# A change to a kernel

A Trainium2 kernel in raw Bass. Each change is traced through the code before it is run; then its result is given, and at the end why.

## The inputs

The reference program's inputs, by name, type and shape:

~~~text
L0_attn_u: float32 [8, 512, 128]
L0_attn_dt: float32 [64]
L0_attn_A: float32 [64]
L0_attn_Bmat: float32 [128, 64]
L0_attn_C: float32 [64, 128]
L0_attn_D: float32 [128]
L0_attn_norm_w: float32 [128]
L0_ffn_w_red: float32 [128, 16]
L0_ffn_wg: float32 [8, 16]
L0_ffn_W1: float32 [8, 128, 256]
L0_ffn_b1: float32 [8, 256]
L0_ffn_W2: float32 [8, 256, 128]
L0_ffn_b2: float32 [8, 128]
L0_c: float32 [8, 128]
L0_wmod: float32 [128, 768]
L1_attn_Wq: float32 [1024, 128]
L1_attn_Wk: float32 [1024, 128]
L1_attn_Wv: float32 [1024, 128]
L1_attn_Wlr: float32 [32, 128]
L1_attn_Wbeta: float32 [32, 128]
L1_attn_Wo: float32 [128, 1024]
L1_attn_W_in_init: float32 [1, 64, 16, 64]
L1_attn_W_out_init: float32 [1, 64, 16, 64]
L1_ffn_Wg: float32 [128, 8]
L1_ffn_W1: float32 [8, 128, 512]
L1_ffn_b1: float32 [8, 512]
L1_ffn_W2: float32 [8, 512, 128]
L1_ffn_b2: float32 [8, 128]
L1_c: float32 [8, 128]
L1_wmod: float32 [128, 768]
~~~

## The kernel

This version passes the check below. Parts that the changes do not touch are left out, as marked.

~~~python
from contextlib import ExitStack
import concourse.bass as bass
from concourse import mybir
ALU = mybir.AluOpType
ACT = mybir.ActivationFunctionType
AX_X = mybir.AxisListType.X
F32 = mybir.dt.float32
BF16 = mybir.dt.bfloat16
I32 = mybir.dt.int32
ds = bass.ds
P = 128
B, L, C = 8, 512, 128
BP = B // 2
CH = 64
NC = L // CH
T = BP * NC
TU = T - BP
TZ = TU + BP // 2
W8 = NC * C
S = 64
# ... lines 21 to 24 left out
H, D = 16, 64
HP = H // 2
HD = H * D
TILES0 = T + E
GRP = 4
ACT_TILES = 5
AHEAD = 6
# ... lines 32 to 36 left out
        self.eng, self.sem, self.base, self.k = eng, sem, 0, 0
    def link(self, ins):
        ins.then_inc(self.sem, 1)
        self.k += 1
        self.eng.wait_ge(self.sem, self.base + self.k)
# ... lines 42 to 51 left out
def program(nc, A):
    ctx = ExitStack()
    with ctx:
        def sb(name, shape, dt=F32):
            return ctx.enter_context(nc.sbuf_tensor(name, shape, dt))
        def sem(name):
            return ctx.enter_context(nc.semaphore(name))
        x_sb = sb("x_sb", [P, T * C])
        mod = [sb(f"mod{l}", [P, BP * 6 * C]) for l in range(2)]
        ident = sb("ident", [P, P])
        ones_f = sb("ones_f", [P, P])
        hT = sb("hT", [P, (T + 1) * P])
# ... lines 64 to 67 left out
        before, before_own, all_ones, own_ones, first_half = (masks[:, n * P:(n + 1) * P] for n in range(5))
# ... lines 69 to 74 left out
        arena = sb("arena", [P, 31744])
# ... lines 76 to 79 left out
        ln_eps, rms_eps = small[:, 96:97], small[:, 97:98]
        dt2, a2, dts, decay = (small[:, 98 + n:99 + n] for n in range(4))
        dt_terms = small[:, 102:106]
        mod_cols = [small[:, 448 + 32 * l:480 + 32 * l] for l in range(2)]
        psum = ctx.enter_context(nc.psum_tensor("psum", [P, 4096], F32))
        ps = [psum[:, 1024 * i:1024 * (i + 1)] for i in (0, 2, 1, 3)]
# ... lines 86 to 117 left out
        mx, m2, slot_f, tile_f, row_f, score, e_sum, n_tiles, t_end, t_start = (route[:, 32 * n:32 * n + 32] for n in range(10))
# ... lines 119 to 144 left out
        group_stats, group_mv, group_rstd, group_bias = (small[:, a:b] for a, b in ((0, 24), (24, 32), (32, 36), (36, 40)))
# ... lines 146 to 148 left out
        qk = [view(2048 * u, 2048) for u in range(2)]
        th = [view(4096 + 1024 * u, 1024) for u in range(2)]
# ... lines 151 to 160 left out
        group_x, t_tok = view(22528, BP * C), view(23040, BP * 64)
# ... lines 162 to 167 left out
        s_sum, junk = small[:, 416:432], small[:, 432:433]
# ... lines 169 to 175 left out
        consts_made, dve_step, pool_step = sem("consts_made"), sem("dve_step"), sem("pool_step")
# ... lines 177 to 184 left out
        a1_w, wlb_in = sem("a1_w"), sem("wlb_in")
        group_taken, group_measured, group_var, group_std, group_rated, group_normed, group_turned, group_hT, group_tok, group_tanh, group_summed, group_rates = (
            sem("group_" + n) for n in ("taken", "measured", "var", "std", "rated", "normed", "turned", "hT", "tok", "tanh", "summed", "rates"))
        own_set, group_scored, group_gated = sem("own_set"), sem("group_scored"), sem("group_gated")
        pe_z, pe_a, pe_vt, pe_kt, pe_pv, pe_pq, pe_pk, pe_pt, pe_ow, pe_wt, pe_gout, pe_y, pe_gin = (
            sem("pe_" + n) for n in ("z", "a", "vt", "kt", "pv", "pq", "pk", "pt", "ow", "wt", "gout", "y", "gin"))
        w_set, eye_set = sem("w_set"), sem("eye_set")
        z_maxed, z_added, mean_step, am_done = (sem(n) for n in ("z_maxed", "z_added", "mean_step", "am_done"))
        z_centered, z_summed, pk_norm, pq_norm, silu_q, silu_k, g_done, wout_new, y_scaled, win_new = (
            sem(n) for n in ("z_centered", "z_summed", "pk_norm", "pq_norm", "silu_q", "silu_k", "g_done", "wout_new", "y_scaled", "win_new"))
        z_exp, vT_out, tanh_q, tanh_k, vtok_out, ktok_out, ptok_out, oT_out, woutT_out = (
            sem(n) for n in ("z_exp", "vT_out", "tanh_q", "tanh_k", "vtok_out", "ktok_out", "ptok_out", "oT_out", "woutT_out"))
        v_scaled, k_scaled, wout_dec, win_dec, x_added = (sem(n) for n in ("v_scaled", "k_scaled", "wout_dec", "win_dec", "x_added"))
        h_stored = [sem(f"h_stored{u}") for u in range(2)]
        lg_mm, lg_out, ex_done, oh_done, cnt_done, rhs_ready, ids_mm, gw = (
            sem(n) for n in ("lg_mm", "lg_out", "ex_done", "oh_done", "cnt_done", "rhs_ready", "ids_mm", "gw"))
        f0_w, f1_b = sem("f0_w"), sem("f1_b")
        slots_in = [sem(f"slots_in{e}") for e in range(AHEAD)]
        y_zeroed, y_sum, weights_made, x_final = (
            sem(n) for n in ("y_zeroed", "y_sum", "weights_made", "x_final"))
        y_scattered = [sem(f"y_scattered{u}") for u in range(2)]
        y_in = [sem(f"y_in{bp}") for bp in range(BP)]
        gathered = [sem(f"gathered{u}") for u in range(2)]
        x_turned, xg_ready, h_mm, hb_ready, hg_ready, w1_chosen, o_mm, o_ready = (
# ... lines 209 to 214 stand in the diff
        out_sem = sem("out_sem")
        y_half = [(y_in[0], 16), (fr_measured[0], BP + 16), (y_in[1], 16), (fr_rates[0], BP + 16),
                  (y_in[2], 16), (fr_normed[0], BP + 16), (y_in[3], 16), (fr_normed_too[0], BP + 16)]
        block = ctx.enter_context(nc.Block())
# ... lines 219 to 222 left out
        def over_tiles(ap, n=NC):
            return ap.unsqueeze(1).to_broadcast([P, n, C])
# ... lines 225 to 227 left out
        def after(eng, sem, n):
            if n > 0:
                eng.wait_ge(sem, n)
# ... lines 231 to 236 left out
        def first_out(bp):
            return ps[2 - bp // 2 * 2][:, bp % 2 * 512:bp % 2 * 512 + P]
# ... lines 239 to 241 left out
        def o_bank(t):
            return ps[0] if t < TU else ps[(t + 1) % 2]
        def oT_buffer(t):
# ... lines 245 to 250 stand in the diff
        def second_rows(c):
            rows = hT[:, 0:T * P].rearrange("p (b t c) -> p b t c", b=BP, t=NC)[:, :, c, :]
            m = mod[1][:, :].rearrange("p (b j c) -> p b j c", j=6, c=C)
# ... lines 254 to 262 left out
        def _(sp):
            col = lambda v: v.rearrange("(a b) -> a b", b=1)
            row = lambda v: v.rearrange("(a b) -> a b", a=1)
            def load_x(bp):
                for be in range(2):
                    sp.dma_start(x_sb[be * CH:(be + 1) * CH, bp * W8:(bp + 1) * W8].rearrange("p (t c) -> p t c", c=C),
                                 A["L0_attn_u"][2 * bp + be].rearrange("(t p) c -> p t c", p=CH)).then_inc(x_in[bp], 16)
# ... lines 270 to 377 left out
        def _(pool):
# ... lines 379 to 445 left out
                return bass.IndirectOffsetOnAxis(ap=table[:, n:n + 1], axis=0)
            def gather_back(n):
                c, bp = divmod(n, BP)
# ... lines 449 to 455 stand in the diff
            for g in range(TILES0 // GRP):
                u = g % 2
                after(pool, gathered[u], g // 2 * (16 * GRP))
                after(pool, x_turned, g - 3)
                apart(pool)
                for t in range(GRP):
                    pool.indirect_dma_start(gx[g % 4][:, t * C:(t + 1) * C], None, h_dram[0][:, :], rows_of(ids_i, g * GRP + t),
                                            bounds_check=B * L - 1, oob_is_err=False).then_inc(gathered[u], 16)
            pool.wait_ge(mod_out, 2 * BP + 2)
# ... lines 465 to 473 stand in the diff
                pool.tensor_tensor(w4, w4, d4.unsqueeze(3).to_broadcast([P, 2, HP, D]), ALU.mult).then_inc(done, 1)
            def decay_out(t):
                pool.wait_ge(pe_ow, t + 1)
                after(pool, wout_new, t - 3)
                decay(w_out, 1, t, wout_dec)
            def decay_in(t):
                pool.wait_ge(pe_z, 2 * t + 2)
                after(pool, win_new, t - 3)
                decay(w_in, 0, t, win_dec)
            def rate(x, k, t, done):
                x3 = x.rearrange("r (h d) -> r h d", d=D)
                pool.tensor_tensor(x3, x3, lr[:, tile_of(t) * 32 + k * H:tile_of(t) * 32 + k * H + H].unsqueeze(2).to_broadcast([P, H, D]),
                                   ALU.mult).then_inc(done, 1)
            def scale_v(t):
                pool.wait_ge(vtok_out, t + 1)
                pool.wait_ge(group_rates, t // BP + 1)
                rate(v_tok[t % 2], 1, t, v_scaled)
            def scale_k(t):
                pool.wait_ge(ktok_out, t + 1)
                pool.wait_ge(group_rates, t // BP + 1)
                rate(k_tok, 0, t, k_scaled)
            def normalise_p(t, k, done):
                pool.wait_ge(z_summed, t + 1 + (k if t == TZ - 1 else 0))
# ... lines 497 to 502 left out
                pool.tensor_tensor(z4, z4, r3.unsqueeze(3).to_broadcast([P, 8, 2, CH]), ALU.mult).then_inc(done, 1)
            def make_g(t):
                pool.wait_ge(am_done, t + 1)
                pool.tensor_tensor(g_tok, g_tok, p_tok, ALU.mult).then_inc(g_done, 1)
            def add_y(t):
                pool.wait_ge(y_scaled, t + 1)
                x = x_sb[:, tile_of(t) * C:(tile_of(t) + 1) * C]
                pool.tensor_tensor(x, x, y_gated, ALU.add).then_inc(x_added, 1)
            def group_gate(c):
                b3, x3, gates = group_tiles(c)
                pool.wait_ge(group_scored, c - 2)
                pool.tensor_tensor(b3, b3, gates, ALU.mult).then_inc(group_gated, 1)
            def group_add(c):
                b3, x3, gates = group_tiles(c)
                pool.wait_ge(group_gated, c - 2)
                pool.wait_ge(group_taken, c)
                pool.tensor_tensor(x3, x3, b3, ALU.add).then_inc(group_taken, 1)
            def second_scale(c):
                rows, scale, shift = second_rows(c)
                pool.wait_ge(n2_normed, BP + c + 1)
                pool.tensor_tensor(rows, rows, scale, ALU.mult).then_inc(n2_scaled, 1)
            def second_shift(c):
                rows, scale, shift = second_rows(c)
# ... lines 526 to 532 stand in the diff
                if i >= 0:
# ... lines 534 to 539 stand in the diff
                    make_g(i)
                if i >= 0:
                    decay_in(i)
                if i >= 0:
                    add_y(i)
                if (c := group_of(i, 12, 3)) is not None:
# ... lines 546 to 548 left out
                if (c := group_of(i, -11, 0, NC - 4)) is not None:
                    second_scale(c)
                if (c := group_of(i, -13, 0, NC - 4)) is not None:
# ... lines 552 to 555 left out
            normalise_p(TU, 0, pq_norm)
# ... lines 557 to 576 left out
            def fetch_rows(e):
                apart(pool)
                for t in range(2):
                    pool.indirect_dma_start(gx1[e][:, t * C:(t + 1) * C], None, h_dram[1][:, :], rows_of(ids_i, e + E * t),
                                            bounds_check=B * L - 1, oob_is_err=False).then_inc(slots_in[e % AHEAD], 16)
            def scatter_rows(e):
                pool.wait_ge(o_ready, TILES0 + 1 + e + 1)
                apart(pool)
                for t in range(2):
                    pool.indirect_dma_start(y_dram[:, :], rows_of(ids_i, e + (2 * E + E * t)), o1_st[e][:, t * C:(t + 1) * C], None,
                                            bounds_check=P + 2 * B * L - 1, oob_is_err=False).then_inc(y_scattered[e % 2], 16)
# ... lines 588 to 596 left out
        def _(act):
# ... lines 598 to 608 left out
            def norm(k, bp):
                act.wait_ge(fr_rates[k], bp + 1)
                after(act, fr_turned[k], bp - 1)
                for t in range(ACT_TILES):
                    n = bp * NC + t
                    last = act.activation(xn[k][bp % 2][:, t * C:(t + 1) * C], x_sb[:, n * C:(n + 1) * C], ACT.Identity,
                                          scale=rstd[:, n:n + 1], bias=sums[:, n:n + 1])
# ... lines 616 to 623 left out
            def first_hT(bp):
                act.wait_ge(cols_set, 1)
                act.wait_ge(fr_turned[0], bp + 1)
                for be in range(2):
                    b = 2 * bp + be
                    last = act.activation(hT[:, bp * W8 + be * L:bp * W8 + (be + 1) * L], ps[bp % 2][:, be * L:(be + 1) * L], ACT.Identity,
                                          scale=mod_cols[0][:, b:b + 1], bias=mod_cols[0][:, B + b:B + b + 1])
                last.then_inc(fr_hT[0], 1)
            def squares(bp):
                after(act, a0_up, bp)
                for be in range(2):
                    b = 2 * bp + be
                    last = act.activation(sq[:, be * L:(be + 1) * L], ps[bp % 2][:, be * L:(be + 1) * L], ACT.Square,
                                          scale=mod_cols[0][:, b:b + 1], bias=mod_cols[0][:, B + b:B + b + 1])
# ... lines 638 to 652 left out
            def second_hT(bp):
                act.wait_ge(fr_turned[1], bp + 1)
                for be in range(2):
                    b = 2 * bp + be
                    last = act.activation(hT[:, bp * W8:(bp + 1) * W8].rearrange("c (t e n) -> c e t n", e=2, n=CH)[:, be],
                                          ps[3 if bp == BP - 1 else 0][:, be * L:(be + 1) * L].rearrange("c (t n) -> c t n", n=CH), ACT.Identity,
                                          scale=mod_cols[0][:, 2 * B + b:2 * B + b + 1], bias=mod_cols[0][:, 3 * B + b:3 * B + b + 1])
# ... lines 660 to 735 left out
            def second_root(c):
                act.wait_ge(n2_var, BP + c + 1)
                act.activation(n2_rstd[c % 2], n2_mv[c % 2].rearrange("p (b k) -> p b k", k=2)[:, :, 1], ACT.Sqrt, bias=ln_eps).then_inc(n2_std, 1)
            def second_norm(c):
                act.wait_ge(n2_rated, BP + c + 1)
                act.wait_ge(pe_pv, min(4 * c + 4, TU))
                if c == NC - 1:
                    act.wait_ge(pe_pq, TZ)
                    act.wait_ge(pe_pk, TZ)
                for bp in range(BP):
                    t = bp * NC + c
                    last = act.activation(hT[:, t * P:(t + 1) * P], x_sb[:, t * C:(t + 1) * C], ACT.Identity,
                                          scale=n2_rstd[c % 2][:, bp:bp + 1], bias=n2_bias[c % 2][:, bp:bp + 1])
                last.then_inc(n2_normed, 1)
            def second_out(c):
# ... lines 751 to 761 stand in the diff
                    last = act.activation(group_x[:, bp * C:(bp + 1) * C], x_sb[:, t * C:(t + 1) * C], ACT.Identity,
                                          scale=group_rstd[:, bp:bp + 1], bias=group_bias[:, bp:bp + 1])
                last.then_inc(group_normed, 1)
            def group_hT_out(c):
                act.wait_ge(group_turned, c + BP)
                for b in range(B):
                    bp, be = divmod(b, 2)
                    at = (bp * NC + c) * P + be * CH
                    last = act.activation(hT[:, at:at + CH], ps[1][:, 512 + b * CH:512 + (b + 1) * CH], ACT.Identity,
                                          scale=mod_cols[1][:, b:b + 1], bias=mod_cols[1][:, B + b:B + b + 1])
                last.then_inc(group_hT, 1)
            def group_tanh_of(c):
                act.wait_ge(group_tok, c + 1)
                after(act, group_summed, c)
                act.activation(t_tok, ps[1 if c else 0][:, 512:768], ACT.Tanh, scale=0.5).then_inc(group_tanh, 1)
            def v_out(t):
                act.wait_ge(pe_pv, t + 1)
                after(act, pe_vt, t - 1)
                act.activation(vT[t % 2], ps[0], ACT.Copy).then_inc(vT_out, 1)
            def v_tok_out(t):
                act.wait_ge(pe_vt, t + 1)
                after(act, pe_gout, t - 1)
                act.activation(by_pairs(v_tok[t % 2]), by_halves(ps[1]), ACT.Copy).then_inc(vtok_out, 1)
            def q_tanh(t):
                act.wait_ge(pe_pq, t + 1)
                after(act, silu_q, t)
                act.activation(th[0], ps[1], ACT.Tanh, scale=0.5).then_inc(tanh_q, 1)
# ... lines 789 to 795 stand in the diff
                act.activation(z, z, ACT.Exp, scale=0.5).then_inc(z_exp, 1)
            def p_tok_out(t):
                act.wait_ge(pe_pt, t + 1)
# ... lines 799 to 801 left out
            def k_tok_out(t):
                act.wait_ge(pe_kt, t + 1)
                after(act, pe_gin, t)
                act.activation(by_pairs(k_tok), by_halves(ps[2]), ACT.Copy).then_inc(ktok_out, 1)
# ... lines 806 to 811 left out
                after(act, pe_a, t)
                act.activation(w_outT, ps[2], ACT.Copy).then_inc(woutT_out, 1)
            def oT_of(t):
# ... lines 815 to 860 stand in the diff
                    oT_of(i - 1)
                if 0 <= i - 1 < TU:
                    p_tok_out(i - 1)
                if 0 <= i - 1 < TU:
                    v_tok_out(i - 1)
                if (c := group_of(i, 7, 2)) is not None:
                    group_root(c)
                if (c := group_of(i, -9, 0, NC - 3)) is not None:
# ... lines 869 to 883 stand in the diff
                if i == TU:
# ... lines 885 to 892 stand in the diff
            exponentials(TU + 1, 1)
            second_root(NC - 2)
            oT_of(TU + 1)
# ... lines 896 to 904 left out
            act.activation(junk, ln_eps, ACT.Exp)
# ... lines 906 to 927 left out
        def _(dve):
# ... lines 929 to 1136 left out
            last = TILES0 // GRP - 1
# ... lines 1138 to 1145 left out
                    rows_out(g + 1, u)
                    add_bias2(g - 1, u, n)
            add_bias2(last - 1, 0, last // 2)
            add_bias2(last, 1, last // 2)
# ... lines 1150 to 1174 stand in the diff
            def group_rates_out(c):
                dve.wait_ge(group_summed, c + 1)
                sums_of = ps[1 if c else 0]
                dve.tensor_scalar(wd.rearrange("r (b t g) -> r b t g", b=BP, t=NC)[:, :, c, :],
                                  sums_of[:, 768:896].rearrange("r (b g) -> r b g", b=BP), BASE_WD * 0.5 / CH, BASE_WD * 0.5, ALU.mult, ALU.add)
                for k in range(2):
                    f = BASE_LR * (0.25, 0.5)[k]
                    last = dve.tensor_scalar(lr.rearrange("r (b t k h) -> r b t k h", b=BP, t=NC, k=2)[:, :, c, k, :],
                                             sums_of[:, 512:640].rearrange("r (b k h) -> r b k h", b=BP, k=2)[:, :, k, :],
                                             f / CH, f, ALU.mult, ALU.add)
                last.then_inc(group_rates, 1)
# ... lines 1186 to 1202 left out
            def second_rate(c):
                dve.wait_ge(n2_std, BP + c + 1)
                chain.link(dve.reciprocal(n2_rstd[c % 2], n2_rstd[c % 2]))
# ... lines 1206 to 1209 left out
            def q_silu(t):
                dve.wait_ge(tanh_q, t + 1)
                after(dve, pe_z, 2 * t - 2)
                dve.scalar_tensor_tensor(qk[t % 2][:, 0:1024], th[0], 1.0, ps[1], ALU.add, ALU.mult).then_inc(silu_q, 1)
            def k_silu(t):
# ... lines 1215 to 1221 stand in the diff
            def centre(t, jh):
                dve.wait_ge(z_maxed, 2 * t + jh + 1)
                after(dve, pe_pt, t - 1)
                after(dve, pe_ow, t - 1)
                dve.tensor_tensor(h3(zs[t % 2][:, jh * 1024:(jh + 1) * 1024]), h3(ps[2 + jh]),
                                  z_max[:, 16 * jh:16 * jh + 16].unsqueeze(2).to_broadcast([P, 16, CH]), ALU.subtract
                                  ).then_inc(z_centered, 1)
            def add_up(t, jh):
                dve.wait_ge(z_exp, 2 * t + jh + 1)
                dve.tensor_reduce(z_sum[t % 2][:, 16 * jh:16 * jh + 16], h3(zs[t % 2][:, jh * 1024:(jh + 1) * 1024]), AX_X, ALU.add
                                  ).then_inc(z_added, 1)
            def invert(t):
                dve.wait_ge(z_added, 2 * t + 2)
                after(dve, pk_norm, t - 1)
                after(dve, pq_norm, t - 1)
                dve.reciprocal(z_rec[t % 2], z_sum[t % 2]).then_inc(z_summed, 1)
            def invert_half(t, k):
                dve.wait_ge(z_added, 2 * t + k + 1)
                dve.wait_ge(pk_norm, t - 1)
                dve.wait_ge(pq_norm, t - 1)
                dve.reciprocal(z_rec[t % 2][:, 16 * k:16 * k + 16], z_sum[t % 2][:, 16 * k:16 * k + 16]).then_inc(z_summed, 1)
            def weigh(t):
                dve.wait_ge(pe_a, t + 1)
                dve.wait_ge(ptok_out, t + 1)
                after(dve, pe_gin, t)
                dve.tensor_tensor(g_tok, p_tok, ps[0], ALU.mult).then_inc(mean_step, 1)
# ... lines 1248 to 1250 left out
            def difference(t):
                dve.wait_ge(mean_step, 2 * t + 2)
                dve.tensor_tensor(h3(g_tok), h3(ps[0]), s_sum.unsqueeze(2).to_broadcast([P, H, D]), ALU.subtract).then_inc(am_done, 1)
            def update_out(t):
                dve.wait_ge(pe_gout, t + 1)
                dve.wait_ge(wout_dec, t + 1)
                dve.tensor_tensor(w_out[t % BP], w_out[t % BP], ps[1], ALU.add).then_inc(wout_new, 1)
            def update_in(t):
                dve.wait_ge(pe_gin, t + 1)
                dve.wait_ge(win_dec, t + 1)
                dve.tensor_tensor(w_in[t % BP], w_in[t % BP], ps[0], ALU.add).then_inc(win_new, 1)
            def gate_y(t):
# ... lines 1263 to 1316 stand in the diff
            maxima(TU + 1, 0)
            centre(TU + 1, 0)
            second_rate(NC - 3)
            update_in(TU - 1)
            add_up(TU + 1, 0)
            invert_half(TU + 1, 0)
            maxima(TU + 1, 1)
            centre(TU + 1, 1)
# ... lines 1325 to 1327 left out
            add_up(TU + 1, 1)
# ... lines 1329 to 1447 left out
        def _(pe):
            def keep_warm(n, out):
                for _ in range(n):
                    pe.matmul(out, ident[:, :], ident[:, :], start=True, stop=True)
# ... lines 1452 to 1592 left out
            last = TILES0 // GRP - 1
            keep_warm(10, ps[3][:, 0:P])
# ... lines 1595 to 1606 left out
            def group_turn(c):
                pe.wait_ge(group_normed, c + BP)
                for bp in range(BP):
# ... lines 1610 to 1616 stand in the diff
                mm.then_inc(group_tok, 1)
            def group_sum(c):
                pe.wait_ge(group_tanh, c + 1)
                t3 = t_tok.rearrange("r (b g) -> r b g", b=BP)
                out = ps[1 if c else 0]
                pe.matmul(out[:, 512:640].rearrange("r (b g) -> r b g", b=BP), own_f, t3[:, :, 0:32], start=True, stop=True)
                for x in range(2):
                    for be in range(2):
                        mm = pe.matmul(out[half(x), 768:896].rearrange("r (b e g) -> r b e g", b=BP, e=2)[:, :, be, :],
                                       own_f[:, be * CH:(be + 1) * CH], t3[:, :, 32 + 16 * x:48 + 16 * x], start=True, stop=True)
                mm.then_inc(group_summed, 1)
            def project(t, j, bank, done, upper=None):
                at = tile_of(t) * P
                for p in range(HP):
                    if p == HP // 2 and upper:
                        pe.wait_ge(*upper)
                    mm = pe.matmul(ps[bank][:, p * P:(p + 1) * P], w_qkv[:, j * HD + p * P:j * HD + (p + 1) * P], hT[:, at:at + P],
                                   start=True, stop=True)
                mm.then_inc(done, 1)
# ... lines 1636 to 1659 left out
            def states_turn(t):
                for j in range(4):
                    for be in range(2):
                        for q in range(2):
                            at = (be * 8 + 2 * j) * D
                            mm = pe.transpose(ps[2][:, col((q, 2), (j, 4), (be, 2))], w_out[t % BP][half(q), at:at + P], eye[half(q), :])
                mm.then_inc(pe_wt, 1)
            def states_q(t):
                z, k = z_step(t)
                for j, e, be, r, q, p, s in pairs(range(4)):
                    at = s * 256 + be * D if t < TU else k * 1024 + (4 * r + j) * 128 + be * D
                    mm = pe.matmul(o_bank(t)[half(r), col((q, 2), (j, 4), (be, 2))], w_out[t % BP][half(q), col((be, 2), (j, 4), (r, 2))],
                                   zs[z % 2][half(q), at:at + D], start=True, stop=True)
                mm.then_inc(pe_ow, 1)
# ... lines 1674 to 1692 left out
            def k_turn(t):
                pe.wait_ge(silu_k, t + 1)
                turn_halves(ps[2], qk[t % 2], lambda p: 1024 + p * P).then_inc(pe_kt, 1)
            def p_turn(t):
                pe.wait_ge(pk_norm, t + 1)
                turn_halves(ps[3], zs[t % 2], lambda n: slot(n // 4, n % 4) * 256 + P).then_inc(pe_pt, 1)
            def v_turn(t):
                pe.wait_ge(vT_out, t + 1)
                turn_halves(ps[1], vT[t % 2], lambda p: p * P).then_inc(pe_vt, 1)
            def a_of(t):
                pe.wait_ge(woutT_out, t + 1)
                pe.wait_ge(oT_out, t + 1)
                pe.wait_ge(vT_out, t + 1)
                for j, e, be, r, q, p, s in heads(range(4)):
                    mm = pe.matmul(ps[0][half(be), col((r, 2), (j, 4), (q, 2))], vT[t % 2][half(r), col((p, HP), (be, 2))],
                                   w_outT[half(r), col((q, 2), (j, 4), (be, 2))], start=True, stop=True)
                mm.then_inc(pe_a, 1)
            def logits_of(t, jh):
                after(pe, win_new, t - 3)
                x4 = qk[t % 2].rearrange("r (k p b n) -> r k p b n", k=2, p=HP, b=2)
                for j, e, be, r, q, p, s in pairs((2 * jh, 2 * jh + 1)):
                    out = ps[2 + jh].rearrange("r (s k b n) -> r s k b n", s=4, k=2, b=2)[half(q), s % 4, :, be, :]
                    mm = pe.matmul(out, w_in[t % BP][half(r), col((be, 2), (p, HP))], x4[half(r), :, p, be, :], start=True, stop=True)
                mm.then_inc(pe_z, 1)
# ... lines 1717 to 1729 left out
            def second_turn(c):
# ... lines 1731 to 1733 left out
                for bp in range(BP):
                    at = (bp * NC + c) * P
                    mm = pe.transpose(ps[3][:, c % 2 * 512 + bp * P:c % 2 * 512 + (bp + 1) * P], hT[:, at:at + P], ident[:, :])
# ... lines 1737 to 1744 left out
            pe.wait_ge(a1_w, 16 * 7)
            pe.wait_ge(w_set, 16 * 80)
            pe.wait_ge(eye_set, 1)
# ... lines 1748 to 1763 stand in the diff
                    y_of(i - 3)
                if summed is not None:
# ... lines 1766 to 1824 stand in the diff
                    logits_of(i, 0)
                    after(pe, ptok_out, i - 1)
                    logits_of(i, 1)
                else:
                    last_logits(2 * i - TU)
                    if i < TZ - 1:
                        pe.wait_ge(ptok_out, i - 1)
                        last_logits(2 * i - TU + 1)
            pe.wait_ge(vtok_out, TU)
            y_of(TU - 1)
            pe.wait_ge(y_scaled, TU)
            pe.wait_ge(pq_norm, TZ - 1)
            pe.wait_ge(wout_new, TU - 3)
            states_q(TU)
            pe.wait_ge(am_done, TU)
            grad_in(TU - 1)
            pe.wait_ge(z_centered, 2 * TZ - 1)
# ... lines 1842 to 1845 left out
            pe.wait_ge(pk_norm, TZ - 1)
            pe.wait_ge(wout_new, TU - 2)
            pe.wait_ge(win_new, TU)
# ... lines 1849 to 1987 left out
~~~

## The check

Each version is built for the chip and then run in the instruction-level simulator with its race detector on. The run must end, and the outputs must be finite and agree with the reference within bounds. A version can fail by a data race, a semaphore race, a deadlock, NaN or inf, wrong values, a read of memory that it has not written, or a refusal by the build. The simulator fills memory that was never written with NaN and refuses most reads of bytes that still belong to an earlier tile.

## Change 1, to the kernel above

~~~diff
--- before.py
+++ after.py
@@ -209,6 +209,7 @@
             sem("ex_" + n) for n in ("x_turned", "xg_ready", "h_mm", "hb_ready", "hg_ready", "w1_chosen", "o_mm", "o_ready"))
         o_stored = [sem(f"o_stored{u}") for u in range(2)]
         back_in = [sem(f"back_in{u}") for u in range(2)]
+        first_back = sem("first_back")
         hot_made = sem("hot_made")
         ids_set, wk_set = fr_var[0], fr_std[0]
         tokens_set, experts_set = fr_rows, fr_hT[0]
@@ -245,6 +246,14 @@
             return oT if t < TU else last_oT[t % 2]
         def group_of(i, ahead, first, n=NC):
             return (i + ahead) // 4 if (i + ahead) % 4 == 0 and first <= (i + ahead) // 4 < n else None
+        def early_of(i, ahead, n=NC):
+            return 1 if i + ahead == 5 else group_of(i, ahead, 2, n)
+        def rows_in(c):
+            return c // 2 * 64 + (64 if c % 2 else 48)
+        def k_bank(t):
+            return 0 if t == 1 else 3
+        def tile_scores(c):
+            return score.rearrange("p (b t) -> p b t", t=NC)[:, :, c].unsqueeze(2).to_broadcast([P, BP, C])
         def group_tiles(c):
             x3 = x_sb[:, :].rearrange("p (b t c) -> p b t c", b=BP, t=NC)[:, :, c, :]
             return back[c % 2].rearrange("p (b c) -> p b c", c=C), x3, mod[0][:, :].rearrange("p (b j c) -> p b j c", j=6, c=C)[:, :, GB, :]
@@ -449,7 +458,7 @@
                 after(pool, group_taken, c - 1)
                 apart(pool)
                 pool.indirect_dma_start(back[c % 2][:, bp * C:(bp + 1) * C], None, o_dram[:, :], rows_of(slot_i, bp * NC + c),
-                                        bounds_check=TILES0 * P - 1, oob_is_err=False).then_inc(back_in[c % 2], 16)
+                                        bounds_check=TILES0 * P - 1, oob_is_err=False).then_inc(back_in[c % 2] if n else first_back, 16)
             pool.wait_ge(tokens_set, BP + 1)
             for u in range(2):
                 pool.wait_ge(h_stored[u], 32)
@@ -465,9 +474,20 @@
             hold_gate(1, GA)
             hold_gate(1, GB)
             finish(pool, 2)
-            for n in range(4 * BP):
+            def group_take(c):
+                b3, x3, gates = group_tiles(c)
+                pool.wait_ge(group_taken, c)
+                pool.wait_ge(back_in[c % 2], rows_in(c))
+                chain.link(pool.tensor_tensor(b3, b3, tile_scores(c), ALU.mult))
+                chain.link(pool.tensor_tensor(b3, b3, gates, ALU.mult))
+                pool.tensor_tensor(x3, x3, b3, ALU.add).then_inc(group_taken, 1)
+            for n in range(2 * BP):
+                gather_back(n)
+            group_take(1)
+            for n in range(2 * BP, 3 * BP):
                 gather_back(n)
             pool.wait_ge(w_set, 16 * 80)
+            group_take(2)
             def decay(w, k, t, done):
                 w4 = w[t % BP].rearrange("r (b p c) -> r b p c", b=2, c=D)
                 d4 = wd[:, tile_of(t) * 32:tile_of(t) * 32 + 32].rearrange("r (b k p) -> r k b p", b=2, k=2)[:, k]
@@ -526,7 +546,7 @@
                 pool.wait_ge(n2_scaled, BP + c + 1)
                 pool.tensor_tensor(rows, rows, shift, ALU.add).then_inc(h_ready, 1)
             for i in range(-1, TU - 1):
-                if i + 17 < T:
+                if 3 <= i and i + 17 < T:
                     gather_back(i + 17)
                 if (c := group_of(i, 10, 3)) is not None:
                     group_add(c)
@@ -534,6 +554,9 @@
                     scale_k(i)
                 normalise_p(i + 1, 0, pq_norm)
                 normalise_p(i + 1, 1, pk_norm)
+                if i < 3:
+                    gather_back(2 * i + 14)
+                    gather_back(2 * i + 15)
                 if i >= 0:
                     decay_out(i)
                 if i >= 0:
@@ -751,11 +774,11 @@
                 act.wait_ge(n2_turned, BP + c + 1)
                 act.activation(hq[:, c * 512:(c + 1) * 512], ps[3][:, c % 2 * 512:c % 2 * 512 + 512], ACT.Copy).then_inc(n2_out, 1)
             def group_root(c):
-                act.wait_ge(group_var, c + 1)
-                after(act, group_normed, c - 1 + BP if c else 0)
+                act.wait_ge(group_var, c + 2)
+                act.wait_ge(group_normed, c - 1 + BP)
                 act.activation(group_rstd, group_mv.rearrange("p (b k) -> p b k", k=2)[:, :, 1], ACT.Sqrt, bias=ln_eps).then_inc(group_std, 1)
             def group_norm(c):
-                act.wait_ge(group_rated, c + 1)
+                act.wait_ge(group_rated, c)
                 act.wait_ge(group_turned, c - 1 + BP)
                 for bp in range(BP):
                     t = bp * NC + c
@@ -789,7 +812,7 @@
             def k_tanh(t):
                 act.wait_ge(pe_pk, t + 1)
                 after(act, silu_k, t)
-                act.activation(th[1], ps[3], ACT.Tanh, scale=0.5).then_inc(tanh_k, 1)
+                act.activation(th[1], ps[k_bank(t)], ACT.Tanh, scale=0.5).then_inc(tanh_k, 1)
             def exponentials(t, jh):
                 z = zs[t % 2][:, jh * 1024:(jh + 1) * 1024]
                 act.wait_ge(z_centered, 2 * t + jh + 1)
@@ -815,46 +838,34 @@
                 act.wait_ge(pe_ow, t + 1)
                 after(act, pe_y, t if t <= TU else t - 1)
                 act.activation(oT_buffer(t), o_bank(t), ACT.Copy).then_inc(oT_out, 1)
-            def first_norm(bp):
-                return act.activation(group_x[:, bp * C:(bp + 1) * C], x_sb[:, bp * W8:bp * W8 + C], ACT.Identity,
-                                      scale=group_rstd[:, bp:bp + 1], bias=group_bias[:, bp:bp + 1])
-            def first_hT_of(bp):
-                for be in range(2):
-                    b = 2 * bp + be
-                    last = act.activation(hT[:, bp * W8 + be * CH:bp * W8 + (be + 1) * CH], first_out(bp)[:, be * CH:(be + 1) * CH], ACT.Identity,
-                                          scale=mod_cols[1][:, b:b + 1], bias=mod_cols[1][:, B + b:B + b + 1])
-                return last
-            act.activation(junk, ln_eps, ACT.Sqrt)
-            group_root(0)
-            act.wait_ge(group_rated, 1)
-            first_norm(0).then_inc(group_normed, 1)
-            first_norm(1).then_inc(group_normed, 1)
-            act.wait_ge(group_turned, 1)
-            first_hT_of(0).then_inc(group_hT, 1)
-            first_norm(2).then_inc(group_normed, 1)
-            first_norm(3).then_inc(group_normed, 1)
-            act.wait_ge(group_turned, 2)
-            first_hT_of(1)
-            group_root(1)
-            act.wait_ge(group_turned, 3)
-            first_hT_of(2)
-            act.wait_ge(group_turned, 4)
-            first_hT_of(3).then_inc(group_hT, 1)
+            def first_root(a, b, n):
+                act.wait_ge(group_var, n)
+                act.activation(group_rstd[:, a:b], group_mv.rearrange("p (b k) -> p b k", k=2)[:, a:b, 1], ACT.Sqrt, bias=ln_eps).then_inc(group_std, 1)
             def group_score(c):
-                act.wait_ge(back_in[c % 2], c // 2 * 64 + 64)
+                act.wait_ge(back_in[c % 2], rows_in(c))
                 for bp in range(BP):
                     rows = back[c % 2][:, bp * C:(bp + 1) * C]
                     last = act.activation(rows, rows, ACT.Copy, scale=score[:, bp * NC + c:bp * NC + c + 1])
                 last.then_inc(group_scored, 1)
-            for i in range(-2, TU + 1):
+            act.activation(junk, ln_eps, ACT.Sqrt)
+            first_root(0, 1, 1)
+            first_root(1, BP, 2)
+            act.activation(junk, ln_eps, ACT.Tanh)
+            q_tanh(0)
+            k_tanh(0)
+            group_tanh_of(0)
+            q_tanh(1)
+            k_tanh(1)
+            exponentials(0, 0)
+            for i in range(0, TU + 1):
                 if 0 <= i - 1 < TU:
                     k_tok_out(i - 1)
-                if i >= 0:
-                    exponentials(i, 1)
-                if 0 <= i + 1 < TZ:
+                exponentials(i, 1)
+                if 1 <= i and i + 1 < TZ:
                     k_tanh(i + 1)
-                if i == -1:
-                    group_tanh_of(0)
+                if i == 0:
+                    group_root(1)
+                    act.activation(junk, ln_eps, ACT.Tanh)
                 if 0 <= i - 1 < TU:
                     w_outT_out(i - 1)
                 if 0 <= i - 1 < TU:
@@ -869,15 +880,15 @@
                     second_root(c)
                     if c == NC - 4:
                         act.activation(junk, ln_eps, ACT.Exp)
-                if (c := group_of(i, 5, 1)) is not None:
+                if (c := early_of(i, 5)) is not None:
                     group_norm(c)
                 if (c := group_of(i, -10, 0, NC - 3)) is not None:
                     second_norm(c)
                 if (c := group_of(i, 11, 3)) is not None:
                     group_score(c)
-                if (c := group_of(i, 4, 1)) is not None:
+                if (c := early_of(i, 4)) is not None:
                     group_hT_out(c)
-                if (c := group_of(i, 3, 1, NC - 1)) is not None:
+                if (c := early_of(i, 3, NC - 1)) is not None:
                     group_tanh_of(c)
                 if 0 <= i < TU:
                     v_out(i)
@@ -885,8 +896,7 @@
                     second_root(NC - 3)
                     act.activation(junk, ln_eps, ACT.Exp)
                     oT_of(TU)
-                if i + 1 >= 0:
-                    exponentials(i + 1, 0)
+                exponentials(i + 1, 0)
                 if i + 2 < TZ:
                     q_tanh(i + 2)
             second_norm(NC - 3)
@@ -1150,25 +1160,44 @@
             finish(dve, 2)
             dve.tensor_copy(eye[0:D, :], ident[0:D, 0:D])
             dve.tensor_copy(eye[D:P, :], ident[D:P, D:P]).then_inc(eye_set, 1)
-            def group_take(c):
-                b3, x3, gates = group_tiles(c)
-                of_tiles = score.rearrange("p (b t) -> p b t", t=NC)[:, :, c].unsqueeze(2).to_broadcast([P, BP, C])
-                dve.wait_ge(back_in[c % 2], c // 2 * 64 + 64)
-                chain.link(dve.tensor_tensor(b3, b3, of_tiles, ALU.mult))
+            def first_take(a, b):
+                b3, x3, gates = (v[:, a:b] for v in group_tiles(0))
+                chain.link(dve.tensor_tensor(b3, b3, tile_scores(0)[:, a:b], ALU.mult))
                 chain.link(dve.tensor_tensor(b3, b3, gates, ALU.mult))
-                dve.tensor_tensor(x3, x3, b3, ALU.add).then_inc(group_taken, 1)
+                return dve.tensor_tensor(x3, x3, b3, ALU.add)
+            def first_measure(a, b):
+                for bp in range(a, b):
+                    last = dve.bn_stats(group_stats[:, bp * 6:(bp + 1) * 6], x_sb[:, bp * W8:bp * W8 + C])
+                last.then_inc(group_measured, 1)
+                dve.wait_ge(group_measured, 1 if a == 0 else 2)
+                for bp in range(a, b):
+                    last = dve.bn_aggr(group_mv[:, 2 * bp:2 * bp + 2], group_stats[:, bp * 6:(bp + 1) * 6])
+                last.then_inc(group_var, 1)
+            def first_norm(a, b):
+                dve.wait_ge(group_std, 1 if a == 0 else 2)
+                chain.link(dve.reciprocal(group_rstd[:, a:b], group_rstd[:, a:b]))
+                for bp in range(a, b):
+                    dve.tensor_scalar(group_x[:, bp * C:(bp + 1) * C], x_sb[:, bp * W8:bp * W8 + C], group_mv[:, 2 * bp:2 * bp + 1],
+                                      group_rstd[:, bp:bp + 1], ALU.subtract, ALU.mult).then_inc(group_normed, 1)
+            def first_hT_of(bp):
+                dve.wait_ge(group_turned, bp + 1)
+                for be in range(2):
+                    b = 2 * bp + be
+                    last = dve.tensor_scalar(hT[:, bp * W8 + be * CH:bp * W8 + (be + 1) * CH], first_out(bp)[:, be * CH:(be + 1) * CH],
+                                             mod_cols[1][:, b:b + 1], mod_cols[1][:, B + b:B + b + 1], ALU.mult, ALU.add)
+                return last
             def group_measure(c):
                 dve.wait_ge(group_taken, c + 1)
                 for bp in range(BP):
                     t = bp * NC + c
                     last = dve.bn_stats(group_stats[:, bp * 6:(bp + 1) * 6], x_sb[:, t * C:(t + 1) * C])
                 last.then_inc(group_measured, 1)
-                dve.wait_ge(group_measured, c + 1)
+                dve.wait_ge(group_measured, c + 2)
                 for bp in range(BP):
                     last = dve.bn_aggr(group_mv[:, 2 * bp:2 * bp + 2], group_stats[:, bp * 6:(bp + 1) * 6])
                 last.then_inc(group_var, 1)
             def group_rate(c):
-                dve.wait_ge(group_std, c + 1)
+                dve.wait_ge(group_std, c + 2)
                 chain.link(dve.reciprocal(group_rstd, group_rstd))
                 mv = group_mv.rearrange("p (b k) -> p b k", k=2)
                 dve.scalar_tensor_tensor(group_bias, mv[:, :, 0], -1.0, group_rstd, ALU.mult, ALU.mult).then_inc(group_rated, 1)
@@ -1215,7 +1244,7 @@
                 dve.wait_ge(tanh_k, t + 1)
                 after(dve, pe_z, 2 * t - 2)
                 after(dve, pe_kt, t - 1)
-                dve.scalar_tensor_tensor(qk[t % 2][:, 1024:2048], th[1], 1.0, ps[3], ALU.add, ALU.mult).then_inc(silu_k, 1)
+                dve.scalar_tensor_tensor(qk[t % 2][:, 1024:2048], th[1], 1.0, ps[k_bank(t)], ALU.add, ALU.mult).then_inc(silu_k, 1)
             def maxima(t, jh):
                 dve.wait_ge(pe_z, 2 * t + jh + 1)
                 dve.tensor_reduce(z_max[:, 16 * jh:16 * jh + 16], h3(ps[2 + jh]), AX_X, ALU.max).then_inc(z_maxed, 1)
@@ -1263,54 +1292,64 @@
                 dve.wait_ge(pe_y, t + 1)
                 after(dve, x_added, t)
                 dve.tensor_tensor(y_gated, y_bank(t), mod_of(1, t % BP, GA), ALU.mult).then_inc(y_scaled, 1)
-            group_take(0)
-            group_measure(0)
-            group_rate(0)
-            group_take(1)
+            dve.wait_ge(first_back, 16)
+            chain.link(first_take(0, 1))
+            first_measure(0, 1)
+            first_norm(0, 1)
+            first_hT_of(0).then_inc(group_hT, 1)
+            dve.wait_ge(back_in[0], rows_in(0))
+            first_take(1, BP).then_inc(group_taken, 1)
+            dve.wait_ge(group_taken, 1)
+            first_measure(1, BP)
+            first_norm(1, BP)
+            first_hT_of(1).then_inc(group_hT, 1)
+            q_silu(0)
+            first_hT_of(2)
+            first_hT_of(3).then_inc(group_hT, 1)
+            k_silu(0)
+            q_silu(1)
+            maxima(0, 0)
+            group_rates_out(0)
+            maxima(0, 1)
+            centre(0, 0)
+            centre(0, 1)
+            k_silu(1)
             group_measure(1)
-            group_take(2)
-            for i in range(-3, TU - 1):
+            add_up(0, 0)
+            add_up(0, 1)
+            invert(0)
+            group_rate(1)
+            for i in range(-1, TU - 1):
                 if i >= 0:
                     mean(i)
                 if i >= 0:
                     difference(i)
-                if i + 2 >= 0:
-                    maxima(i + 2, 0)
+                maxima(i + 2, 0)
                 if i >= 0:
                     gate_y(i)
-                if (c := group_of(i, 3, 1, NC - 1)) is not None:
+                if (c := early_of(i, 3, NC - 1)) is not None:
                     group_rates_out(c)
-                if i + 2 >= 0:
-                    maxima(i + 2, 1)
-                if i + 2 >= 0:
-                    centre(i + 2, 0)
-                if i + 2 >= 0:
-                    centre(i + 2, 1)
-                if i + 2 >= 0:
-                    add_up(i + 2, 0)
+                maxima(i + 2, 1)
+                centre(i + 2, 0)
+                centre(i + 2, 1)
+                add_up(i + 2, 0)
                 if i >= 0:
                     update_in(i)
                 q_silu(i + 3)
-                if i + 2 >= 0:
-                    add_up(i + 2, 1)
+                add_up(i + 2, 1)
                 k_silu(i + 3)
-                if i == -3:
-                    group_rates_out(0)
-                    group_rate(1)
                 if (c := group_of(i, 8, 2)) is not None:
                     group_rate(c)
                 if (c := group_of(i, -8, 0, NC - 3)) is not None:
                     second_rate(c)
-                if i + 2 >= 0:
-                    invert(i + 2)
+                invert(i + 2)
                 if i >= 0:
                     update_out(i)
                 if (c := group_of(i, 9, 2)) is not None:
                     group_measure(c)
                 if (c := group_of(i, -5, 0, NC - 2)) is not None:
                     second_measure(c)
-                if i + 1 >= 0:
-                    weigh(i + 1)
+                weigh(i + 1)
             mean(TU - 1)
             difference(TU - 1)
             gate_y(TU - 1)
@@ -1610,7 +1649,7 @@
                     mm = pe.transpose(ps[1][:, 512 + bp * P:512 + (bp + 1) * P], group_x[:, bp * C:(bp + 1) * C], ident[:, :])
                 mm.then_inc(group_turned, 1)
             def group_tokens(c):
-                pe.wait_ge(group_hT, c + 2)
+                pe.wait_ge(group_hT, c + 3)
                 for bp in range(BP):
                     at = (bp * NC + c) * P
                     mm = pe.matmul(ps[1 if c else 0][:, 512 + bp * 64:512 + (bp + 1) * 64], hT[:, at:at + P], w_lb, start=True, stop=True)
@@ -1748,16 +1787,36 @@
             pe.wait_ge(wlb_in, 32)
             pe.wait_ge(own_set, 1)
             def first_turn(bp):
-                return pe.transpose(first_out(bp), group_x[:, bp * C:(bp + 1) * C], ident[:, :])
-            for bp in range(2):
                 pe.wait_ge(group_normed, bp + 1)
-                first_turn(bp).then_inc(group_turned, 1)
+                pe.transpose(first_out(bp), group_x[:, bp * C:(bp + 1) * C], ident[:, :]).then_inc(group_turned, 1)
+            keep_warm(12, ps[1][:, 0:P])
+            first_turn(0)
             pe.wait_ge(group_hT, 1)
-            for i in range(TZ):
-                turned, tokens, summed = group_of(i, 2, 1), group_of(i, 1, 1, NC - 1), group_of(i, 0, 1, NC - 1)
+            project(0, 0, 1, pe_pq)
+            first_turn(1)
+            project(0, 1, 3, pe_pk)
+            first_turn(2)
+            first_turn(3)
+            pe.wait_ge(group_hT, 2)
+            pe.wait_ge(silu_q, 1)
+            project(1, 0, 1, pe_pq)
+            group_tokens(0)
+            pe.wait_ge(silu_k, 1)
+            logits_of(0, 0)
+            group_sum(0)
+            logits_of(0, 1)
+            pe.wait_ge(group_rates, 1)
+            project(1, 1, k_bank(1), pe_pk)
+            pe.wait_ge(z_centered, 1)
+            pe.wait_ge(silu_q, 2)
+            pe.wait_ge(silu_k, 2)
+            logits_of(1, 0)
+            pe.wait_ge(z_centered, 2)
+            logits_of(1, 1)
+            for i in range(2, TZ):
+                turned, tokens, summed = early_of(i, 2), early_of(i, 1, NC - 1), early_of(i, 0, NC - 1)
                 if turned is not None:
-                    after(pe, silu_q, i if i < 3 else 0)
-                    after(pe, vtok_out, i - 2)
+                    pe.wait_ge(vtok_out, i - 2)
                     group_turn(turned)
                 if i >= 3:
                     pe.wait_ge(vtok_out, i - 2)
@@ -1766,59 +1825,45 @@
                     group_sum(summed)
                 if tokens is not None:
                     group_tokens(tokens)
-                if i >= 2:
-                    after(pe, group_rates, 1 if i == 2 else 0)
-                    after(pe, am_done, i - 2)
-                    project(i - 2, 2, 0, pe_pv)
+                after(pe, am_done, i - 2)
+                project(i - 2, 2, 0, pe_pv)
                 after(pe, silu_q, i if i < 3 else 0)
                 after(pe, y_scaled, i - 2)
                 upper = None
                 if turned is not None:
-                    upper = group_hT, turned + 2
+                    upper = group_hT, turned + 3
                 if tokens is not None:
                     upper = group_tanh, tokens + 1
                 if summed is not None:
                     upper = group_rates, summed + 1
                 project(i if i < TU else 2 * i - TU, 0, 1, pe_pq, upper)
-                if i == 0:
-                    pe.wait_ge(group_normed, 3)
-                    first_turn(2).then_inc(group_turned, 1)
-                    pe.wait_ge(group_normed, 4)
-                    first_turn(3).then_inc(group_turned, 1)
                 if i >= 3:
                     pe.wait_ge(vT_out, i - 1)
                     grad_in(i - 3)
-                if i >= 2:
-                    pe.wait_ge(z_centered, 2 * i - 1)
-                    k_turn(i - 2)
-                after(pe, z_centered, 2 * i)
+                pe.wait_ge(z_centered, 2 * i - 1)
+                k_turn(i - 2)
+                pe.wait_ge(z_centered, 2 * i)
                 if i < TU:
                     project(i, 1, 3, pe_pk)
                 else:
                     project(2 * i - TU + 1, 0, 3, pe_pk)
-                if i == 0:
-                    group_tokens(0)
-                    group_sum(0)
-                if i >= 2:
-                    pe.wait_ge(ktok_out, i - 1)
-                    after(pe, wout_new, i - 5)
-                    states_turn(i - 2)
-                    pe.wait_ge(pq_norm, i - 1)
-                    after(pe, vT_out, 1 if i == 2 else 0)
-                    after(pe, win_new, i - 2)
-                    states_q(i - 2)
+                pe.wait_ge(ktok_out, i - 1)
+                after(pe, wout_new, i - 5)
+                states_turn(i - 2)
+                pe.wait_ge(pq_norm, i - 1)
+                after(pe, vT_out, 1 if i == 2 else 0)
+                after(pe, win_new, i - 2)
+                states_q(i - 2)
                 if i >= 3:
                     pe.wait_ge(silu_q, i + 1)
                     grad_out(i - 3)
-                if i >= 2:
-                    pe.wait_ge(silu_k, i + 1)
-                    p_turn(i - 2)
-                    a_of(i - 2)
-                    if i == 2:
-                        pe.wait_ge(silu_q, i + 1)
-                    after(pe, wout_new, i - 2)
-                    v_turn(i - 2)
-                after(pe, z_centered, i if i == 1 else 0)
+                pe.wait_ge(silu_k, i + 1)
+                p_turn(i - 2)
+                a_of(i - 2)
+                if i == 2:
+                    pe.wait_ge(silu_q, i + 1)
+                after(pe, wout_new, i - 2)
+                v_turn(i - 2)
                 pe.wait_ge(silu_q, i + 1)
                 pe.wait_ge(silu_k, i + 1)
                 if i < TU:
~~~

### Trace

1. Hunks in order.
- Adds semaphore `first_back`.
- Adds helpers `early_of`, `rows_in`, `k_bank`, `tile_scores`.
- `gather_back(0)` now increments `first_back`.
- Pool gains `group_take` for c=1,2; the gathers are reordered before and inside its loop.
- ACT: `group_root` and `group_norm` counts shift, `k_tanh` reads `ps[k_bank(t)]`, first norm and first hT work leave, and a new prologue appears.
- DVE: `first_take`, `first_measure`, `first_norm`, `first_hT_of` and a prologue appear; the loop starts at -1.
- PE: tiles 0 and 1 are peeled off and the loop starts at 2. `group_hT` thresholds rise by one.

2. Gather counts. c=0 puts 16 on `first_back` and 48 on `back_in[0]`; `rows_in(0)`=48. c=1 gives 64 on `back_in[1]`; `rows_in(1)`=64. c=2 gives 48+64=112=`rows_in(2)`; c=3 gives 128. Can a c=2 gather feed the wait for 48? It first executes `after(pool, group_taken, c - 1)`, so 1, which DVE raises only after that wait. Likewise c=3 needs `group_taken` 2, raised after `group_take(1)` saw 64. Every wait demands the full sum of what is outstanding, as the Trainium skill's DMA page requires for completion.

3. Are all gathers issued once? Prologue gives n=0..11; loop i=-1 gives 12,13, i=0 14,15, i=1 16,17, i=2 18,19; i=3 gives 20 through `i + 17`. None is missing. n=16 waits `group_taken` 3, supplied by `group_take(2)`. n=20 waits 4, from `group_add(3)` at i=2.

4. Pool `group_take(1)`. It waits `group_taken` 1 first, so DVE's use of `score` and of x in `first_take` precedes its reads. Products are linked with `chain.link`, and the final add reads the linked `b3`. Operands are SBUF fp32, with broadcasts as in `decay`, so no PSUM reaches GpSimd. The definition of `chain` inside the Pool block is in lines left out; `pool_step` exists, but the printed lines do not show the binding.

5. Group semaphores. `group_measured` and `group_var`: 1, 2, then c+2, and `group_root(1)` waits 3. `group_std`: 1, 2, then 3; `group_rate(1)` waits 3. `group_rated`: `group_rate(1)` makes 1, and `group_norm(1)` waits 1. `group_normed`: DVE gives 1..4, `group_norm(1)` 5, and `group_turn(1)` waits 5. `group_hT`: bp 0 gives 1, bp 1 gives 2, bp 3 gives 3, `group_hT_out(1)` 4. `group_tokens(0)` waits 3 and `upper` for turned=1 waits 4. All agree.

6. Same-engine reads on DVE. The Vector page warns that a statistic used by the next op as a scalar is read stale without a wait. `group_rstd` passes through `chain.link`; `group_mv` was already waited for through `group_std`; x in the second half is waited for by `dve.wait_ge(group_taken, 1)`, and in the first by `chain.link(first_take(0, 1))`. Two [P,1] fp32 scalars with a PSUM input are legal for `first_hT_of`.

7. Overwrites around the statistics. ACT's `group_root(1)` rewrites `group_rstd` after `group_normed` 4, so DVE's readers are done. `group_norm(1)` rewrites `group_x` after `group_turned` 4 and `group_rated` 1. `group_measure(1)` rewrites `group_mv` after both `group_std` increments and `group_turned` 4 were waited for. Each overwrite has its wait.

8. PE prologue against PSUM. `keep_warm(12, ps[1][:, 0:P])` follows `eye_set`, which DVE raises after its last `add_bias2`; the last reader of ps[1] before it is in lines left out. `first_turn(0)` uses ps[2] bank 0, `first_turn(1)` ps[2] bank 1, 2 and 3 the two banks of ps[0]. `project(0,0)` fills ps[1] and `project(0,1)` ps[3]. DVE reading ps[0] bank 0 beside PE writing bank 1 touches different banks, which the PSUM page permits. `project(1,0)` overwrites ps[1] after `silu_q` 1. `group_tokens(0)` enters ps[0] upper after `group_hT` 3, when the first_out reads are complete.

9. Continuing: `logits_of(0, 0)` enters ps[2] after `group_hT` 2, with qk[0] covered by `silu_q` 1 and `silu_k` 1. `logits_of(0, 1)` enters ps[3] after `silu_k` 1. `group_sum(0)` waits `group_tanh` 1. Does `project(1, 1, k_bank(1), pe_pk)` hit rates still being read in ps[0]? `pe.wait_ge(group_rates, 1)` precedes it. Then `k_tanh(1)` and `k_silu(1)` both read ps[0]; the loop's `project(0, 2, 0, pe_pv)` comes after the wait for `silu_k` 2. `logits_of(1, ·)` wait `z_centered` 1 and 2. No open access remains.

10. Cross-engine cycle, prologue. DVE needs `group_std` 1 (ACT, needing `group_var` 1), then `group_turned` 1 (PE, needing `group_normed` 1). PE `project(0,0)`, then `first_turn(1)` needs `group_normed` 2, which DVE gives without PE. `q_silu(0)` needs ACT `q_tanh(0)`, needing `pe_pq` 1: done. `k_silu(0)` needs `pe_pk` 1, before `first_turn(2)`. ACT `group_tanh_of(0)` needs `group_tok` 1, after `group_hT` 3 and `silu_q` 1, both earlier on DVE. `q_silu(1)`, `maxima(0,0)`, `group_rates_out(0)`, `maxima(0,1)` follow PE's order. `k_silu(1)` needs `tanh_k` 2, after `group_rates` 1. It advances.

11. Into the loops. DVE `add_up(0,1)` needs ACT i=0 `exponentials(0,1)`. `group_rate(1)` needs `group_root(1)`, also ACT i=0, needing `group_var` 3 which DVE gave beforehand. DVE i=-1: `maxima(1,0)` needs PE's `logits_of(1,0)`, `q_silu(2)` needs PE i=2 `project(2,0)` and ACT `q_tanh(2)` at i=0, whose `v_out(0)` needs `pe_pv` 1 from the same PE trip. `k_silu(2)` needs `k_turn(0)` and `k_tanh(2)` at ACT i=1. Fine.

12. Moved group 1. `early_of` gives turned at PE i=3, tokens 4, summed 5; ACT hT at 1, tanh at 2; DVE rates at 2. The steady c=2 gives PE 6,7,8, ACT 4,5, DVE 5: the same distances. At PE i=3 `pe.wait_ge(vtok_out, 1)` frees ps[1] after `v_turn(0)`, and ACT's `v_tok_out(0)` precedes `group_hT_out(1)` in i=1. Between them stands `group_score(3)`, needing gathers 14,15 at Pool i=0, whose prior waits include `ktok_out` 1 and `z_summed` 2. The last is DVE `invert(1)`, fed by `exponentials(1,1)` earlier in ACT i=1. No cycle. `project(4,·)` at i=4 has hT of c=1 through `upper` at i=3. Where `y_bank` lies is left out.

13. Middle and end. Trips from i=6 keep the former distances, with `group_hT` one higher throughout. The removed guards `i >= 2` and `i + 2 >= 0` are always true in the new ranges; the ACT `k_tanh` guard skips only tile 1, already done. Aliased semaphores suggest economy, but the total cannot be formed.

14. Weighing: no printed line leaves an access unordered or a wait unmet. The riskiest new access is tile 1's k projection into ps[0], closed by `pe.wait_ge(group_rates, 1)` before it and `pe.wait_ge(silu_k, 2)` after it. What remains is the unseen Pool `chain`, the semaphore total and ps[1]'s earlier readers. The forecast is a pass.

Verdict before the run: it passes the check (chance of passing: 77 in 100).

### Result

The version passed the check. It also gave the right result on a Trainium2 chip.

## Why change 1 passed

A near version failed with a data race:

~~~text
RaceCondition: Single-core race (core 0)
WRITE(arena) without proper synchronization with prior op READ(arena) which is PE instruction #555, but this WRITE is only synchronized with PE instructions through #542.
Prior Instruction I-6987 :  PE Matmult out=[dt.float32@psum_set+1024:[[4096, 128], [1, 128]]] in=[dt.float32@ident_set:[[128, 128], [1, 128]], dt.float32@arena_set+22528:[[31744, 128], [1, 128]]] start_tensor_calc=True stop_tensor_calc=True is_transpose=True tile_size=(128, 128) tile_position=(0, 0) 
[cut]
~~~

From that version to this one:

~~~diff
--- before.py
+++ after.py
@@ -1788,5 +1788,4 @@
             pe.wait_ge(own_set, 1)
             def first_turn(bp):
-                return pe.transpose(first_out(bp), group_x[:, bp * C:(bp + 1) * C], ident[:, :])
                 pe.wait_ge(group_normed, bp + 1)
                 pe.transpose(first_out(bp), group_x[:, bp * C:(bp + 1) * C], ident[:, :]).then_inc(group_turned, 1)
~~~

The easiest place to break is the handover of `group_x` from DVE to PE. The change moves its writer to DVE's `first_norm`, while PE's prologue reads it in `first_turn`. What orders them is `pe.wait_ge(group_normed, bp + 1)`: `first_norm` increments `group_normed` once per `bp`, so `first_turn(bp)` starts only after its own 128 columns are written.

The near version shows what that line prevents. There an early `return pe.transpose(...)` stood before the wait, making the wait and `.then_inc(group_turned, 1)` unreachable. The message names a PE transpose reading `arena_set+22528` (`group_x` at `bp` 0) into `psum_set+1024` (`first_out(0)`). A later arena write was ordered against PE only through #542, while this read is #555. The message does not name the writer; it is likely DVE's `first_norm(0, 1)`. The rule, from the message, is that a write needs synchronization with a prior read on another engine.

The lost increment would also leave DVE's `dve.wait_ge(group_turned, bp + 1)` unmet; the race was reported instead, so that stall was not run.

For the next overwrite, `group_norm(1)` waits `group_turned` 4, one increment per `first_turn`.

The trace in hindsight. The forecast was right. Steps 5, 7 and 10 carry the deciding order: `group_normed` 1 to 4, `group_turned` 4 before the rewrite, and PE "needing `group_normed` 1". The line was never quoted, and step 14 ranked the k projection into ps[0] as riskiest instead.

Step 10 is false in "`group_normed` 2, which DVE gives without PE": DVE first executes `first_hT_of(0)`, which waits `group_turned` 1 from PE. That `first_turn(0)` is already issued, so no cycle follows.

Steps 4, 8 and 13 left the Pool `chain`, ps[1]'s earlier readers and the semaphore total open on left-out lines. The result shows the simulator and build accepted all three; the chip's right result is a separate observation.

To carry over. When the writer of a shared buffer moves to another engine and the reader is put in a helper, check that the wait and the increment in that helper are reachable, before and on the read.
